# A change to a kernel

A Trainium2 kernel in raw Bass. Each change is traced through the code before it is run; then its result is given, and at the end why.

## The inputs

From the reference program:

~~~python
kernel_name = 'mk_seq_postln_d1_jaxref_r8_5dfa99'
~~~

The reference program's inputs, by name, type and shape:

~~~text
L0_attn_x: float32 [4, 1024, 128]
L0_attn_Wq: float32 [128, 128]
L0_attn_bq: float32 [128]
L0_attn_Wk: float32 [128, 128]
L0_attn_bk: float32 [128]
L0_attn_Wv: float32 [128, 128]
L0_attn_bv: float32 [128]
L0_attn_Wo: float32 [128, 128]
L0_attn_bo: float32 [128]
L0_ffn_router_prob: float32 [4, 256, 4]
L0_ffn_norm_w: float32 [128]
L0_ffn_norm_b: float32 [128]
L0_ffn_q_w: float32 [128, 128]
L0_ffn_q_b: float32 [128]
L0_ffn_k_w: float32 [128, 128]
L0_ffn_k_b: float32 [128]
L0_ffn_v_w: float32 [128, 128]
L0_ffn_v_b: float32 [128]
L0_ffn_o_w: float32 [128, 128]
L0_ffn_o_b: float32 [128]
~~~

## The kernel

This version passes the check below. Parts that the changes do not touch are left out, as marked.

~~~python
from contextlib import ExitStack
import concourse.bass as bass
from concourse import mybir
ALU = mybir.AluOpType
ACT = mybir.ActivationFunctionType
AX_X = mybir.AxisListType.X
F32 = mybir.dt.float32
BF16 = mybir.dt.bfloat16
I32 = mybir.dt.int32
P = 128
B = 4
T = 1024
D = 128
TT = T // P
EPS = 1e-5
H1 = 16
HD1 = D // H1
TOP = T // 5
HALF = TOP // 2
PAIRS = H1 // 2
H2 = 8
HD2 = D // H2
SEG = 4
K_SLOTS = (0, 1, 0, 1, 2, 0)
Q_SLOTS = (0, 0, 1, 1, 0, 2)
SLOTS = len(K_SLOTS)
ROWS = 16 * SLOTS
GUARD = 2
KR = ROWS + GUARD
VW = 32
QTS = 4
RING = 4
AHEAD = 2
SHIFTS = tuple(range(28, 0, -3)) + (0,)
ROUNDS = len(SHIFTS)
class Layer:
    def __init__(self, index):
        self.one = index == 1
        self.units = PAIRS if self.one else 2 * H2
        self.u0 = 0 if self.one else PAIRS
        self.qw = HALF if self.one else P
        self.nq = QTS * self.qw
        self.scale = HD1 ** -0.5 if self.one else D ** -0.5
        self.hd = HD1 if self.one else HD2
    def slot(self, u):
        return (u if self.one else u // 2) % RING
    def q0(self, u):
        return 0 if self.one else u % 2 * self.nq
L1, L2 = Layer(1), Layer(2)
BANK_STEPS = {"q", "k", "v", "norm", "round", "position", "at", "y", "xt", "q2", "k2", "v2", "ft", "fo"}
PREPARE = ([(0, "q", 0), (1, "q", 1), (2, "squares", 0), (2, "k", 0), (3, "k", 1), (4, "norm", 0), (5, "norm", 1)]
           + [(6 + r, "round", r) for r in range(ROUNDS)]
           + [(17 + i, "positions", i) for i in range(4)]
           + [(18, "v", 0), (19, "v", 1), (21, "position", 0)]
           + [(21 + s // 2, "spread", s) for s in range(SLOTS)])
BETWEEN_1 = [(0, "at", 0), (1, "at", 1), (2, "y", 0), (3, "y", 1), (4, "norm1", 0), (8, "norm2", 0), (12, "norm3", 0),
             (13, "xt", 0), (14, "xt", 1), (15, "q2", 0), (16, "q2", 1), (17, "k2", 0), (18, "k2", 1),
             (19, "v2", 0), (20, "v2", 1)]
BETWEEN_2 = [(0, "at", 0), (1, "at", 1), (2, "y", 0), (3, "y", 1), (4, "norm1", 0), (7, "norm2", 0), (10, "norm3", 0),
             (11, "xt", 0), (12, "xt", 1), (13, "q2", 0), (14, "q2", 1), (15, "k2", 0), (16, "k2", 1),
             (21, "v2", 0), (22, "v2", 1)]
FINISH = [(5, "ft", 0), (6, "ft", 1), (8, "fo", 0), (9, "fo", 1), (11, "norm4", 0), (14, "norm5", 0)]
SEL_VECTOR, SEL_VECTOR_ALONE = 6, 12
VECTOR_STEPS = {"first": 56, "loop1": 102, "last1": 50, "head2": 50, "loop2": 51, "last2": 47, "end": 1}
class Segment:
    def __init__(self, name, before, times, layer=None, after=None, prepare=False, between=False, finish=False):
        self.name, self.layer, self.next_layer = name, layer, after
        self.prepare, self.between, self.finish = prepare, between, finish
        self.units = n = layer.units if layer else 0
        self.slot_kt = (1, 4, 6, 7) if layer is L1 else (1, 5)
        self.slots = len(self.slot_kt)
        self.steps = {}
        for on, todo in ((prepare, PREPARE), (between, BETWEEN_1 if layer is L1 else BETWEEN_2), (finish, FINISH)):
            for slot, step, i in todo if on else ():
                self.steps.setdefault(slot, []).append((step, i))
        order = []
        if layer is None:
            order += [x for slot in sorted(self.steps) for x in self.steps[slot]]
            order += [("gather", 0), ("gather", 1), ("guard", 0)] if after else []
        for u in range(n):
            at = [self.steps.get(u * self.slots + j, []) for j in range(self.slots)]
            guard = [("guard", u + 1)] if self.has(u + 1) else []
            turn = [("turn", u - 1)] if u else []
            if layer.one:
                if u + AHEAD < n or after is L1:
                    order += [("gather", u + AHEAD)]
                order += at[0] + guard + turn + at[1] + ([("scatter", u - 1)] if u else []) + at[2] + at[3]
            else:
                order += at[0] + guard + turn + at[1]
        if layer:
            order += [("turn", n - 1)] + ([("scatter", n - 1)] if layer.one else [])
        bank = {"gather", "guard", "turn", "scatter"} | BANK_STEPS
        uses = [x for x in order if x[0] in bank]
        self.index = {key: i for i, key in enumerate(uses)}
        self.uses, self.before, self.times = len(uses), before, times
        self.after = before + times * len(uses)
    def has(self, u):
        return u < self.units or self.next_layer is not None
    def unit(self, u):
        if u < self.units:
            return self.layer, self.batch, u
        if self.next_layer is self.layer:
            return self.layer, self.batch + 1, u - self.units
        return self.next_layer, 0, u - self.units
    def loads(self, u):
        n = self.units
        if self.layer.one:
            if u + 3 < n or self.next_layer is L1:
                return [u + 3]
            return [n + 2 * (u - 6)] if u >= 6 else []
        return [u + 4] if u % 2 == 0 and self.has(u + 4) else []
    def x0(self):
        return self.it * self.uses + self.before
    def at(self, it, batch, other=None, done=None):
        self.it, self.batch, self.other, self.done = it, batch, other, done
        return self
    def x(self, *key):
        return self.it * self.uses + (self.before + self.index[key])
def segments():
    plan = [("first", 1, {"after": L1, "prepare": True}),
            ("loop1", B - 1, {"layer": L1, "after": L1, "prepare": True}),
            ("last1", 1, {"layer": L1, "after": L2, "between": True}),
            ("head2", 1, {"layer": L2, "after": L2, "between": True}),
            ("loop2", B - 2, {"layer": L2, "after": L2, "between": True, "finish": True}),
            ("last2", 1, {"layer": L2, "finish": True}),
            ("end", 1, {"finish": True})]
    out, before = [], 0
    for name, times, what in plan:
        out.append(Segment(name, before, times, **what))
        before = out[-1].after
    return out
def run(engine, body):
    first, loop1, last1, head2, loop2, last2, end = segments()
    body(first.at(0, None, 0))
    with engine.Fori(0, B - 1) as i:
        body(loop1.at(i, i, i + 1))
    body(last1.at(0, B - 1, 0))
    body(head2.at(0, 0, 1))
    with engine.Fori(0, B - 2) as i:
        body(loop2.at(i, i + 1, i + 2, i))
    body(last2.at(0, B - 1, None, B - 2))
    body(end.at(0, None, None, B - 1))
def build(nc, t_in, out):
    ctx = ExitStack()
    with ctx:
        def sb(name, shape, dt=F32):
            return ctx.enter_context(nc.sbuf_tensor(name, shape, dt))
        def ps(name, shape, dt=F32):
            return ctx.enter_context(nc.psum_tensor(name, shape, dt))
        def sem(name):
            return ctx.enter_context(nc.semaphore(name))
        def dram(name, shape, dt):
            return nc.dram_tensor(name, shape, dt, kind="Internal").ap()
        k1_dram = dram("k1_parts", (B, D, SLOTS, T), BF16)
        k2_dram = dram("k2_parts", (B, D, SLOTS, T), BF16)
        q2_dram = dram("q2_parts", (B, D, SLOTS, T), BF16)
        pos_dram = dram("positions", (B, H1, T), BF16)
        att1_dram = dram("attention1", (B, P, TT * D), F32)
        att2_dram = dram("attention2", (B, P, TT * D), F32)
# ... lines 160 to 168 left out
        ident_b = sb("ident_b", [P, P], BF16)
        same_head = sb("same_head", [P, P], BF16)
        iota_u = sb("iota_u", [P, TOP], BF16)
        iota_i = sb("iota_i", [P, TOP], I32)
        iota_p = sb("iota_p", [P, 2])
        iota_pi = sb("iota_pi", [P, 2], I32)
        lane = sb("lane", [P, 2], I32)
        digit = sb("digit", [P, ROUNDS], I32)
        ones_t = sb("ones_t", [P, T])
        xT = sb("xT", [P, T])
# ... lines 179 to 188 left out
        found = sb("found", [P, 3], I32)
        count = sb("count", [P, 2])
        count_b = sb("count_b", [P, 1], BF16)
        rest = sb("rest", [P, T])
        k_part = [sb(f"k_part{i}", [P, T], BF16) for i in range(3)]
# ... lines 194 to 210 left out
        power = sb("power", [P, TT])
        keys = sb("keys", [KR, RING, T], BF16)
        queries = sb("queries", [KR, RING, T], BF16)
        values = sb("values", [P, RING, TT * 2 * VW])
        sel = sb("sel", [P, 2, 2, TT, TOP], BF16)
        sel_t = sb("sel_t", [HALF, 2, 2, 2, T], BF16)
        pos_b = sb("pos_b", [HALF, 2, 2, T], BF16)
        probs = sb("probs", [P, RING, 512])
        mx = sb("mx", [P, 2, QTS])
        mx_rest = sb("mx_rest", [P, QTS])
        g_part = sb("g_part", [P, 2, GUARD, QTS], BF16)
        g_row = sb("g_row", [GUARD * QTS, RING, P], BF16)
        pv_sb = sb("pv_sb", [P, 2, P])
        den = sb("den", [P, QTS])
        o_sel = sb("o_sel", [HALF, QTS, HD1])
        o_rest = sb("o_rest", [HALF, QTS, HD1])
        o_part = sb("o_part", [HALF, 2, QTS, 3, HD1], BF16)
        mbank = [ps(f"mbank{i}", [P, 1024]) for i in range(2)]
        sbank = [ps(f"sbank{i}", [P, 512]) for i in range(2)]
        vbank = ps("vbank", [P, 512])
        xbank = ps("xbank", [P, 512])
        xbank_b = xbank[:, :].bitcast(BF16)
        w_in, w_zero = sem("weights_loaded"), sem("weights_zeroed")
        c_pool, c_vec, c_rdy = sem("constants_pool"), sem("constants_vector"), sem("constants_ready")
        xT_in, mid_in, fin_in_s = sem("xT_loaded"), sem("between_loaded"), sem("finish_loaded")
        n2_rdy, cnt_rdy, pos_rdy = sem("norms_ready"), sem("count_ready"), sem("positions_ready")
        pos_out = sem("positions_stored")
        qp_rdy, kp_rdy, qs_rdy = sem("q_parts_ready"), sem("k_parts_ready"), sem("q_slots_ready")
        k1_out, qk2_out = sem("k1_parts_stored"), sem("second_parts_stored")
        p_step, v_step = sem("pool_step"), sem("vector_step")
        kv_in = [sem(f"unit_loaded{i}") for i in range(RING)]
        pb_in = [sem(f"position_rows_loaded{i}") for i in range(2)]
        sel_v, sel_p, selt_v = sem("sel_vector"), sem("sel_pool"), sem("sel_t_ready")
        max_mm, max_red = sem("max_scores"), sem("max_reduced")
        gp_rdy, on_rdy = sem("guard_parts"), sem("outputs_normed")
        x_mm, x_read = sem("small_bank_written"), sem("small_bank_read")
        guard_in = [sem(f"guard_rows_loaded{i}") for i in range(RING)]
        score_mm, exp_done, pv_mm, pv_ev = sem("scores"), sem("exponentials"), sem("values_added"), sem("values_copied")
        att_out, p_var = sem("attention_stored"), sem("variance_eps")
        x1_rdy, x1_out, xh_rdy = sem("x1_ready"), sem("x1_stored"), sem("x_hat_ready")
        sd_rdy, rt_rdy = sem("variance_ready"), sem("deviation_ready")
        y_rdy, y_out = sem("output_ready"), sem("output_stored")
        p_hold, v_hold, s_hold = sem("pool_hold"), sem("vector_hold"), sem("dma_hold")
        FREE_S, FREE_M, FREE_P, FREE_V, FREE_A = 2, 2, RING, 1, 16
        def unit_no(b, L, u):
            return b * 8 + u if L.one else b * 16 + (B * 8 + u)
        def tile_no(b, L, u, kt):
            return b * (8 * TT) + (u * TT + kt) if L.one else b * (16 * TT) + ((B * 8 + u) * TT + kt)
        def qt_no(b, L, u, q):
            return b * (8 * QTS) + (u * QTS + q) if L.one else b * (16 * QTS) + ((B * 8 + u) * QTS + q)
        def kv_count(b, L, u):
            return b * 64 + 32 * (u // RING + 1) if L.one else b * 96 + (B * 64 + 48 * (u // 2 // RING + 1))
        def guard_count(b, L, u):
            return b * 64 + 32 * (u // RING + 1) if L.one else b * 128 + (B * 64 + 32 * (u // RING + 1))
        def att_stored(b, L):
            return b * 16 + (FREE_A if L.one else 16 * B + FREE_A)
        def norm_no(seg, which):
            first = {"last1": 0, "head2": 2, "loop2": 4, "last2": 2 * B, "end": 2 * B + 1}[seg.name]
            if seg.name == "loop2":
                return seg.it * 3 + (first + which)
            if seg.name in ("last2", "end"):
                return first + (B - 2)
            return first + which
        def dve_tiles(seg):
            return SEL_VECTOR_ALONE if seg.layer is None else SEL_VECTOR
        def slot_read(engine, seg, u):
            if u >= 3 and ("gather", u - 2) not in seg.index:
                engine.wait_ge(x_mm, seg.x0())
            elif u >= 2 or seg.units:
                engine.wait_ge(x_mm, seg.x("gather", u - 2) + 1)
        block = ctx.enter_context(nc.Block())
        @block.sync
        def _(sp):
            for dst, name in ((wqT, "WqT"), (wkT, "WkT"), (wvT, "WvT"), (woT, "WoT"),
                              (q2w, "q_wT"), (k2w, "k_wT"), (v2w, "v_wT")):
                sp.dma_start(dst[:, :], t_in[name]).then_inc(w_in, 16)
            for i, name in enumerate(("bq", "bv", "bo", "v_b")):
                sp.dma_start(rows[:, i, :], t_in[name]).then_inc(w_in, 16)
            for i, name in enumerate(("bk", "q_b", "k_b", "norm_w", "norm_b")):
                sp.dma_start(cols[:, i:i + 1], t_in[name]).then_inc(w_in, 16)
            sp.sem_inc(att_out, FREE_A)
# ... lines 292 to 296 left out
            def one(dram, b):
                return dram[bass.ds(b, 1)]
            def heads16(dram, b, g):
                return one(dram, b)[:, 16 * g:16 * g + 16].rearrange("b r s t -> (b r s) t")
            def tokens(dram, b):
                return one(dram, b).rearrange("b (a p) d -> (b p) a d", p=P)
            def held(sem_, value):
                sp.wait_ge(sem_, value)
                sp.sem_inc(s_hold, 1)
            def load_unit(L, b, u):
                s, g = L.slot(u), u if L.one else u // 2
                if L.one:
                    sp.dma_start(keys[0:ROWS, s, :], heads16(k1_dram, b, g)).then_inc(kv_in[s], 16)
                    sp.dma_start(values[:, s, :], v1_all[:, g].rearrange("p a b c -> p (a b c)")).then_inc(kv_in[s], 16)
                else:
                    sp.dma_start(keys[0:ROWS, s, :], heads16(k2_dram, b, g)).then_inc(kv_in[s], 16)
                    sp.dma_start(values[:, s, 0:TT * VW], v2_all[:, g].rearrange("p a b -> p (a b)")).then_inc(kv_in[s], 16)
                    sp.dma_start(queries[0:ROWS, s, :], heads16(q2_dram, b, g)).then_inc(kv_in[s], 16)
            def load_positions(b, u):
                sp.dma_start(pos_b[:, u % 2], one(pos_dram, b)[:, 2 * u:2 * u + 2].broadcast_to([HALF, 2, T]))\
                  .then_inc(pb_in[u % 2], 16)
            def guard_rows(seg, u):
                sp.wait_ge(x_read, seg.x("guard", u) + 1)
                L, b, v = seg.unit(u)
                s, q0 = L.slot(v), L.q0(v)
                for g in range(GUARD):
                    sp.dma_start(queries[ROWS + g:ROWS + g + 1, s, q0:q0 + L.nq].rearrange("p (a b) -> p a b", a=QTS),
                                 g_row[QTS * g:QTS * g + QTS, v % RING, 0:L.qw]).then_inc(guard_in[v % RING], 16)
# ... lines 325 to 348 left out
            def load_xT(seg):
                sp.dma_start(xT[:, :], one(t_in["xT"], seg.other).rearrange("b d t -> (b d) t")).then_inc(xT_in, 16)
            def store_k1(seg):
                held(kp_rdy, seg.other + 1)
                for s in range(SLOTS):
                    sp.dma_start(one(k1_dram, seg.other)[:, :, s].rearrange("b d t -> (b d) t"),
                                 k_part[K_SLOTS[s]][:, :]).then_inc(k1_out, 16)
            def store_positions(seg):
                held(pos_rdy, seg.other + 1)
                sp.dma_start(one(pos_dram, seg.other).rearrange("b h t -> (b h) t"), pos_row[0:P:8, :]).then_inc(pos_out, 16)
            def prepared(seg):
                held(k1_out, seg.other * 96 + 96)
                held(x_read, seg.x("v", 1) + 1)
            def load_between(seg):
                held(att_out, att_stored(seg.other, L1) + 16)
                for dst, src in ((x_tok[:, :, :], tokens(t_in["x"], seg.other)),
                                 (att_in[:, :, :].rearrange("p t d -> p (t d)"),
                                  one(att1_dram, seg.other).rearrange("b p n -> (b p) n"))):
                    sp.dma_start(dst, src).then_inc(mid_in, 16)
            def store_x1(seg):
                held(x1_rdy, seg.other + 1)
                sp.dma_start(one(x1_dram, seg.other).rearrange("b p n -> (b p) n"),
                             x1[:, :, :].rearrange("p t d -> p (t d)")).then_inc(x1_out, 16)
            def store_q2(seg):
                held(qp_rdy, seg.other + (B + 1))
                for s in range(SLOTS):
                    sp.dma_start(one(q2_dram, seg.other)[:, :, s].rearrange("b d t -> (b d) t"),
                                 q_part[Q_SLOTS[s]][:, :]).then_inc(qk2_out, 16)
            def store_k2(seg):
                held(kp_rdy, seg.other + (B + 1))
                for s in range(SLOTS):
                    sp.dma_start(one(k2_dram, seg.other)[:, :, s].rearrange("b d t -> (b d) t"),
                                 k_part[K_SLOTS[s]][:, :]).then_inc(qk2_out, 16)
            def projected(seg):
                held(qk2_out, seg.other * 192 + 192)
                held(x1_out, seg.other * 16 + 16)
                held(x_read, seg.x("v2", 1) + 1)
            def load_finish(seg):
                held(att_out, att_stored(seg.done, L2) + 16)
                for dst, src in ((fin_in, att2_dram), (x1_in, x1_dram)):
                    sp.dma_start(dst[:, :, :].rearrange("p t d -> p (t d)"),
                                 one(src, seg.done).rearrange("b p n -> (b p) n")).then_inc(fin_in_s, 16)
            def store_output(seg):
                held(y_rdy, seg.done + 1)
                sp.dma_start(tokens(out, seg.done), y_sb[:, :, :]).then_inc(y_out, 16)
            def output_stored(seg):
                held(y_out, seg.done * 16 + 16)
            UNIT_DMAS = {("loop1", "start"): (load_xT,), ("last1", "start"): (load_between,),
# ... lines 397 to 426 left out
        def _(pool):
            pool.memset(o2w[:, :, :], 0.0).then_inc(w_zero, 1)
            pool.memset(o2b[:, :, :], 0.0).then_inc(w_zero, 1)
            pool.memset(ident[:, :], 0.0).then_inc(c_pool, 1)
            pool.memset(same_head[:, :], 1.0).then_inc(c_pool, 1)
            pool.iota(iota_i[:, :], pattern=[[1, TOP]], base=1, channel_multiplier=0).then_inc(c_pool, 1)
            pool.iota(iota_pi[:, :], pattern=[[HALF, 2]], base=1, channel_multiplier=1).then_inc(c_pool, 1)
# ... lines 434 to 441 left out
            def split(no, src, part, rdy):
                n = no * 3
                pool.tensor_tensor(part[0][:, :], src[:, :], ones_t[:, :], ALU.mult).then_inc(p_step, 1)
                pool.wait_ge(p_step, n + 1)
                pool.tensor_tensor(rest[:, :], src[:, :], part[0][:, :], ALU.subtract).then_inc(p_step, 1)
                pool.wait_ge(p_step, n + 2)
                pool.tensor_tensor(part[1][:, :], rest[:, :], ones_t[:, :], ALU.mult).then_inc(p_step, 1)
                pool.wait_ge(p_step, n + 3)
                pool.tensor_tensor(part[2][:, :], rest[:, :], part[1][:, :], ALU.subtract).then_inc(rdy, 1)
            def split_q(seg):
                pool.wait_ge(x_read, seg.x("q", 1) + 1)
                split(seg.other * 2, q32, q_part, qp_rdy)
            def split_k(seg):
                pool.wait_ge(x_read, seg.x("k", 1) + 1)
                pool.wait_ge(qp_rdy, seg.other + 1)
                split(seg.other * 2 + 1, k32, k_part, kp_rdy)
            def split_q2(seg):
                pool.wait_ge(x_read, seg.x("q2", 1) + 1)
                split(seg.other * 2 + 2 * B, q32, q_part, qp_rdy)
            def split_k2(seg):
                pool.wait_ge(x_read, seg.x("k2", 1) + 1)
                pool.wait_ge(qp_rdy, seg.other + (B + 1))
                split(seg.other * 2 + (2 * B + 1), k32, k_part, kp_rdy)
            def sel_tiles(seg, u):
                n, v = seg.units, seg.unit(u)[2]
                if seg.prepare and u >= n:
                    pool.wait_ge(x_read, seg.x("position", 0) + 1)
                slot_read(pool, seg, u)
                pool.sem_inc(p_hold, 1)
# ... lines 471 to 475 left out
            def deviations(no):
                pool.wait_ge(sd_rdy, no + 1)
                pool.tensor_tensor(var[:, :], mv[:, :, 1], eps_t[:, :], ALU.add).then_inc(p_var, 1)
                pool.wait_ge(p_var, no + 1)
                pool.tensor_tensor(rstd[:, :], var[:, :], power[:, :], ALU.pow).then_inc(rt_rdy, 1)
# ... lines 481 to 510 left out
        def _(act):
            def exps(seg, u, kt):
                L, n = seg.layer, tile_no(seg.batch, seg.layer, u, kt)
                act.wait_ge(score_mm, n + 1)
                act.wait_ge(pv_mm, n + (1 - RING + FREE_P))
                act.activation(probs[:, kt % RING, 0:L.nq], sbank[kt % 2][:, 0:L.nq], ACT.Exp,
                               scale=L.scale).then_inc(exp_done, 1)
            def copy_queries(seg, u):
                act.wait_ge(x_mm, seg.x("gather", u) + 1)
                v = seg.unit(u)[2]
                act.activation(queries[0:ROWS, v % RING, 0:L1.nq], xbank[0:ROWS, 0:L1.nq], ACT.Copy).then_inc(x_read, 1)
            def copy_values(seg, u):
                L = seg.layer
                act.wait_ge(pv_mm, tile_no(seg.batch, L, u, TT - 1) + (1 + FREE_P))
                act.activation(pv_sb[:, u % 2, 0:L.qw], vbank[:, 0:L.qw], ACT.Copy).then_inc(pv_ev, 1)
            def halves(dst, i):
                return dst[:, 512 * i:512 * i + 512]
            def step(seg, name, i):
                if name == "spread":
                    if i == 0:
                        act.wait_ge(qp_rdy, seg.other + 1)
                    to = q_slots[:, :, :, :].rearrange("p t (g h) (x d s) -> p (t g) h x d s", h=2, x=2, s=SLOTS)
                    frm = q_part[Q_SLOTS[i]][:, :].rearrange("p (a h d) -> p a h d", h=2, d=HD1)
                    for h in range(2):
                        act.activation(to[:, :, h, h, :, i], frm[:, :, h, :], ACT.Copy).then_inc(qs_rdy, 1)
                if name not in ("q", "k", "v", "norm", "at", "xt", "q2", "k2", "v2", "ft"):
                    return
                act.wait_ge(x_mm, seg.x(name, i) + 1)
                if name == "q":
                    ins = act.activation(halves(q32, i), xbank[:, :], ACT.Copy)
                elif name == "k":
                    ins = act.activation(halves(k32, i), xbank[:, :], ACT.Identity, bias=cols[:, 0:1])
                elif name == "v":
                    if seg.layer is not None and i == 0:
                        act.wait_ge(kv_in[3], kv_count(seg.batch, L1, 7))
                        act.wait_ge(kv_in[2], kv_count(seg.batch, L1, 6))
                        act.wait_ge(kv_in[1], kv_count(seg.batch, L1, 5))
                        act.wait_ge(kv_in[0], kv_count(seg.batch, L1, 4))
                    frm = xbank[:, :].rearrange("p (t g h d) -> p g t h d", g=PAIRS, h=2, d=HD1)
                    act.activation(v1_all[:, :, 4 * i:4 * i + 4, 0, 0:HD1], frm[:, :, :, 0, :], ACT.Copy)
                    ins = act.activation(v1_all[:, :, 4 * i:4 * i + 4, 1, 0:HD1], frm[:, :, :, 1, :], ACT.Copy)
                elif name == "norm":
                    ins = act.activation(halves(norms, i), xbank[:, :], ACT.Copy)
                elif name == "at":
                    ins = act.activation(halves(tr, i), xbank[:, :], ACT.Copy)
                elif name == "xt":
                    ins = act.activation(halves(tr, i), xbank[:, :], ACT.Identity, bias=cols[:, 4:5], scale=cols[:, 3:4])
                elif name == "q2":
                    ins = act.activation(halves(q32, i), xbank[:, :], ACT.Identity, bias=cols[:, 1:2])
                elif name == "k2":
                    ins = act.activation(halves(k32, i), xbank[:, :], ACT.Identity, bias=cols[:, 2:3])
                elif name == "v2":
                    if seg.layer is L2 and i == 0:
                        for s in range(RING):
                            act.wait_ge(kv_in[s], kv_count(seg.batch, L2, 8 + 2 * s))
                    ins = act.activation(v2_all[:, :, 4 * i:4 * i + 4, 0:HD2],
                                         xbank[:, :].rearrange("p (t h d) -> p h t d", h=H2, d=HD2), ACT.Copy)
                elif name == "ft":
                    ins = act.activation(halves(fin_tr, i), xbank[:, :], ACT.Copy)
                ins.then_inc(x_read, 1)
            def slot(seg, n):
                for name, i in seg.steps.get(n, ()):
                    step(seg, name, i)
            def body(seg):
                L = seg.layer
# ... lines 576 to 582 left out
                for u in range(L.units):
                    for kt in range(TT):
                        exps(seg, u, kt)
                        if kt == 1 and u:
                            copy_values(seg, u - 1)
                        if kt == 0 and ("gather", u + AHEAD) in seg.index:
                            copy_queries(seg, u + AHEAD)
                        for j, at in enumerate(seg.slot_kt):
                            if kt == at:
                                slot(seg, u * seg.slots + j)
                copy_values(seg, L.units - 1)
# ... lines 594 to 599 left out
        def _(dve):
            STEPS = VECTOR_STEPS
            done = [0, 0]
            def own(seg, ins):
                done[1] += 1
                ins.then_inc(v_step, 1)
                dve.wait_ge(v_step, seg.it * STEPS[seg.name] + (done[0] + done[1]))
# ... lines 607 to 617 left out
            dve.wait_ge(c_pool, 8)
            dve.tensor_copy(ident_b[:, :], ident[:, :]).then_inc(c_vec, 1)
            dve.tensor_copy(iota_u[:, :], iota_i[:, :]).then_inc(c_vec, 1)
            dve.tensor_copy(iota_p[:, :], iota_pi[:, :]).then_inc(c_vec, 1)
            dve.tensor_scalar(lane[:, 1:2], lane[:, 0:1], 7, None, ALU.bitwise_and).then_inc(c_vec, 1)
            dve.wait_ge(c_vec, 14)
            for r in range(ROUNDS - 1):
                dve.tensor_scalar(digit[:, r:r + 1], lane[:, 1:2], SHIFTS[r], None, ALU.logical_shift_left).then_inc(c_vec, 1)
            dve.tensor_scalar(digit[:, ROUNDS - 1:], lane[:, 1:2], 1, None, ALU.min).then_inc(c_vec, 1)
            dve.wait_ge(c_vec, 14 + ROUNDS)
            dve.sem_inc(max_red, FREE_M)
            dve.nop().then_inc(c_rdy, 1)
            def squares(seg):
                dve.wait_ge(x_read, seg.x("q", 1) + 1)
                own(seg, dve.tensor_tensor(cum[:, :], q32[:, :], q32[:, :], ALU.mult))
                own(seg, dve.tensor_reduce(n2[:, :], cum[:, :].rearrange("p (a d) -> p a d", d=HD1), AX_X, ALU.add))
                dve.tensor_copy(n2rep[:, :, :, :].rearrange("p t h c -> p (t h) c"),
                                n2[:, :].rearrange("p (a o) -> p a o", o=1).broadcast_to([P, TT * H1, 8])).then_inc(n2_rdy, 1)
            def round_start(seg, r):
                if r == 0:
                    dve.wait_ge(x_read, seg.x("norm", 1) + 1)
                    own(seg, dve.memset(found[:, 0:1], 0))
                own(seg, dve.tensor_tensor(found[:, 1:2], found[:, 0:1], digit[:, r:r + 1], ALU.bitwise_or))
                own(seg, dve.tensor_scalar(cmp[:, :], norms[:, :], found[:, 1:2].bitcast(F32), None, ALU.is_ge,
                                           ALU.add, accum_out=count[:, 0:1]))
                dve.tensor_scalar(count_b[:, :], count[:, 0:1], TOP - 0.5, None, ALU.is_ge).then_inc(cnt_rdy, 1)
            def round_finish(seg, r):
                dve.wait_ge(x_mm, seg.x("round", r) + 1)
                dve.tensor_scalar(count[:, 1:2], xbank[:, 0:1], -1.0, float(1 << SHIFTS[r]), ALU.add, ALU.mult)\
                   .then_inc(x_read, 1)
                dve.wait_ge(x_read, seg.x("round", r) + 1)
                if r < ROUNDS - 1:
                    own(seg, dve.tensor_copy(found[:, 2:3], count[:, 1:2]))
                else:
                    own(seg, dve.tensor_scalar(found[:, 2:3], count[:, 1:2], 1.0, None, ALU.min))
                own(seg, dve.tensor_tensor(found[:, 0:1], found[:, 0:1], found[:, 2:3], ALU.bitwise_or))
            def positions(seg, part):
                limit = found[:, 0:1].bitcast(F32)
                if part == 0:
                    own(seg, dve.tensor_scalar(cmp[:, :], norms[:, :], limit, None, ALU.is_gt, ALU.add,
                                               accum_out=count[:, 0:1]))
                    own(seg, dve.tensor_scalar(count[:, 1:2], count[:, 0:1], -1.0, float(TOP), ALU.mult, ALU.add))
                    own(seg, dve.tensor_scalar(norms[:, :], norms[:, :], limit, None, ALU.is_equal))
                elif part == 1:
                    own(seg, dve.tensor_tensor_scan(cum[:, :], ones_t[:, :], norms[:, :], 0.0, ALU.mult, ALU.add))
                    own(seg, dve.scalar_tensor_tensor(norms[:, :], cum[:, :], count[:, 1:2], norms[:, :],
                                                      ALU.is_le, ALU.mult))
                elif part == 2:
                    own(seg, dve.tensor_tensor(cmp[:, :], cmp[:, :], norms[:, :], ALU.add))
                    own(seg, dve.tensor_tensor_scan(cum[:, :], ones_t[:, :], cmp[:, :], 0.0, ALU.mult, ALU.add))
                else:
                    dve.tensor_tensor(pos_row[:, :], cum[:, :], cmp[:, :], ALU.mult).then_inc(pos_rdy, 1)
            def position_columns(seg):
                dve.wait_ge(x_mm, seg.x("position", 0) + 1)
                if seg.layer is not None:
                    dve.wait_ge(sel_p, seg.batch * 8 + 8)
                dve.tensor_copy(pos_col[:, :, :], xbank_b.rearrange("p (t h c) -> p t h c", t=TT, c=8)[:, :, :, 0])\
                   .then_inc(x_read, 1)
                dve.wait_ge(x_read, seg.x("position", 0) + 1)
            def build_sel(seg, u):
                v = seg.unit(u)[2]
                slot_read(dve, seg, u)
                for i in range(dve_tiles(seg)):
                    h, t = i // TT, i % TT
                    ins = dve.tensor_scalar(sel[:, v % 2, h, t, :], iota_u[:, :], pos_col[:, t, 2 * v + h:2 * v + h + 1],
                                            None, ALU.is_equal)
                ins.then_inc(sel_v, 1)
            def build_sel_t(seg, u):
                dve.wait_ge(pb_in[u % 2], seg.batch * 64 + 16 * (u // 2 + 1))
                for h in range(2):
                    for half in range(2):
                        ins = dve.tensor_scalar(sel_t[:, u % 2, h, half, :], pos_b[:, u % 2, h, :],
                                                iota_p[0:HALF, half:half + 1], None, ALU.is_equal)
                ins.then_inc(selt_v, 1)
            def maximum(seg, u, q):
                L, b, v = seg.unit(u)
                dve.wait_ge(max_mm, qt_no(b, L, v, q) + 1)
                dve.tensor_reduce(mx[0:L.qw, v % 2, q:q + 1], mbank[q % 2][0:L.qw, :], AX_X, ALU.max).then_inc(max_red, 1)
            def guard_parts(seg, u):
                L, b, v = seg.unit(u)
                w = L.qw
                dve.wait_ge(max_red, qt_no(b, L, v, QTS - 1) + (1 + FREE_M))
                g, m = g_part[0:w, v % 2], mx[0:w, v % 2, :]
                own(seg, dve.tensor_scalar(g[:, 0, :], m, -1.0, None, ALU.mult))
                own(seg, dve.scalar_tensor_tensor(mx_rest[0:w, :], m, -1.0, g[:, 0, :], ALU.mult, ALU.subtract))
                dve.tensor_copy(g[:, 1, :], mx_rest[0:w, :]).then_inc(gp_rdy, 1)
            def guard_copy(seg, u):
                L, b, v = seg.unit(u)
                dve.wait_ge(x_mm, seg.x("guard", u) + 1)
                dve.tensor_copy(g_row[:, v % RING, 0:L.qw], xbank_b[0:GUARD * QTS, 0:L.qw]).then_inc(x_read, 1)
            def norm_outputs(seg, u):
                L, w, d = seg.layer, seg.layer.qw, seg.layer.hd
                x = seg.x("turn", u) + 1
                dve.wait_ge(x_mm, x)
                turned = xbank[0:w, 0:P].rearrange("p (g r) -> p g r", r=VW)
                own(seg, dve.reciprocal(den[0:w, :], turned[:, :, d]))
                share = den[0:w, :].rearrange("p (g o) -> p g o", o=1).broadcast_to([w, QTS, d])
                if not L.one:
                    t0, c0 = QTS * (u % 2), HD2 * (u // 2)
                    if u == 0:
                        dve.wait_ge(att_out, att_stored(seg.batch, L2))
                    dve.tensor_tensor(att[:, t0:t0 + QTS, c0:c0 + HD2], turned[:, :, 0:d], share, ALU.mult).then_inc(x_read, 1)
                    return
                dve.tensor_tensor(o_sel[:, :, :], turned[:, :, 0:d], share, ALU.mult).then_inc(x_read, 1)
                dve.wait_ge(x_read, x)
                parts = o_part[:, u % 2]
                own(seg, dve.tensor_copy(parts[:, :, 0, :], o_sel[:, :, :]))
# ... lines 725 to 727 left out
            def sum_scattered(seg, u):
                dve.wait_ge(x_mm, seg.x("scatter", u) + 1)
                if u == 0:
                    dve.wait_ge(att_out, att_stored(seg.batch, L1))
                x = xbank[:, 0:TT * 2 * 3 * HD1].rearrange("p (t h s d) -> p t h d s", t=TT, h=2, s=3)
                dve.tensor_reduce(att[:, :, 16 * u:16 * u + 8], x[:, :, 0], AX_X, ALU.add)
                dve.tensor_reduce(att[:, :, 16 * u + 8:16 * u + 16], x[:, :, 1], AX_X, ALU.add).then_inc(x_read, 1)
            def statistics(seg, src):
                for t in range(TT):
                    ins = dve.bn_stats(stats[:, t, :], src[:, t, :])
                own(seg, ins)
                dve.sem_inc(v_hold, 1)
                for t in range(TT):
                    ins = dve.bn_aggr(mv[:, t, :], stats[:, t, :])
                ins.then_inc(sd_rdy, 1)
            def normalise(no, src, dst, rdy):
                dve.wait_ge(rt_rdy, no + 1)
                for t in range(TT):
                    ins = dve.tensor_scalar(dst[:, t, :], src[:, t, :], mv[:, t, 0:1], rstd[:, t:t + 1],
                                            ALU.subtract, ALU.mult)
                ins.then_inc(rdy, 1)
# ... lines 749 to 765 left out
            def finish(seg, name, i):
# ... lines 767 to 775 left out
                elif name == "y":
                    dve.wait_ge(mid_in, seg.other * 32 + 32)
                    dve.wait_ge(x_mm, seg.x("y", i) + 1)
                    dve.tensor_tensor(zt[:, t0:t0 + 4, :].rearrange("p t d -> p (t d)"), xbank[:, :],
                                      x_tok[:, t0:t0 + 4, :].rearrange("p t d -> p (t d)"), ALU.add).then_inc(x_read, 1)
                    dve.wait_ge(x_read, seg.x("y", i) + 1)
                elif name == "fo":
                    dve.wait_ge(fin_in_s, seg.done * 32 + 32)
                    dve.wait_ge(x_mm, seg.x("fo", i) + 1)
                    dve.scalar_tensor_tensor(fin_in[:, t0:t0 + 4, :].rearrange("p t d -> p (t d)"),
                                             x1_in[:, t0:t0 + 4, :].rearrange("p t d -> p (t d)"), 2.0, xbank[:, :],
                                             ALU.mult, ALU.add).then_inc(x_read, 1)
                    dve.wait_ge(x_read, seg.x("fo", i) + 1)
            def slot(seg, n, between=()):
                for name, i in seg.steps.get(n, ()):
                    start(seg, name, i)
                for work in between:
                    work()
                for name, i in seg.steps.get(n, ()):
                    finish(seg, name, i)
# ... lines 796 to 858 left out
        def _(pe):
            def with_row(dst, lhsT, rhs, bias):
                pe.matmul(dst, lhsT, rhs, start=True, stop=False)
                return pe.matmul(dst, ones_row[:, :], bias, start=False, stop=True)
            def tile(bank, t, w=P):
                return bank[:, t * w:t * w + w]
            def small_bank(seg, *key):
                if seg.before + seg.index[key]:
                    pe.wait_ge(x_read, seg.x(*key))
            def gather(seg, u):
                small_bank(seg, "gather", u)
# ... lines 870 to 874 left out
                for h in range(2):
                    for t in range(TT):
                        ins = pe.matmul(xbank[0:ROWS, h * TOP:h * TOP + TOP], q_slots[:, t, 2 * v + h, :],
                                        sel[:, v % 2, h, t, :], start=(t == 0), stop=(t == TT - 1))
                ins.then_inc(x_mm, 1)
            def max_scores(seg, u, q, halves=(0, 1)):
                L, b, v = seg.unit(u)
                i, s = qt_no(b, L, v, q), L.slot(v)
                if 0 in halves:
                    if q == 0:
                        pe.wait_ge(kv_in[s], kv_count(b, L, v))
                        if L.one:
                            pe.wait_ge(x_read, seg.x("gather", u) + 1)
                    pe.wait_ge(max_red, i + (1 - 2 + FREE_M))
                c0 = L.q0(v) + q * L.qw
                for c in halves:
                    ins = pe.matmul(mbank[q % 2][0:L.qw, c * 512:c * 512 + 512], queries[0:ROWS, s, c0:c0 + L.qw],
                                    keys[0:ROWS, s, c * 512:c * 512 + 512], start=True, stop=True)
                if 1 in halves:
                    ins.then_inc(max_mm, 1)
            def turn_guard(seg, u):
                L, b, v = seg.unit(u)
                w = L.qw
                small_bank(seg, "guard", u)
                pe.wait_ge(gp_rdy, unit_no(b, L, v) + 1)
                pe.transpose(xbank_b[0:GUARD * QTS, 0:w], g_part[0:w, v % 2].rearrange("p a b -> p (a b)"),
                             ident_b[0:w, 0:w]).then_inc(x_mm, 1)
            def scores(seg, u, kt):
                L, b = seg.layer, seg.batch
                s, q0 = L.slot(u), L.q0(u)
                if kt == 0:
                    pe.wait_ge(guard_in[u % RING], guard_count(b, L, u))
                pe.wait_ge(exp_done, tile_no(b, L, u, kt) + (1 - 2 + FREE_S))
                pe.matmul(sbank[kt % 2][:, 0:L.nq], keys[:, s, kt * P:kt * P + P],
                          queries[:, s, q0:q0 + L.nq], start=True, stop=True).then_inc(score_mm, 1)
            def add_values(seg, u, kt):
                L, b = seg.layer, seg.batch
# ... lines 912 to 914 left out
                s, w = L.slot(u), L.qw
                for g in range(QTS):
                    c = (kt * 2 + g // 2) * VW if L.one else kt * VW
                    ins = pe.matmul(vbank[VW * g:VW * g + VW, 0:w], values[:, s, c:c + VW],
                                    probs[:, kt % RING, g * w:g * w + w], start=(kt == 0), stop=(kt == TT - 1))
                ins.then_inc(pv_mm, 1)
            def values_behind(seg, u, kt):
                if u or kt >= 2:
                    add_values(seg, u if kt >= 2 else u - 1, (kt - 2) % TT)
            def turn_outputs(seg, u):
                L, w = seg.layer, seg.layer.qw
                small_bank(seg, "turn", u)
                pe.wait_ge(pv_ev, unit_no(seg.batch, L, u) + (1 + FREE_V))
                pe.transpose(xbank[0:w, 0:P], pv_sb[:, u % 2, 0:w], ident[:, :]).then_inc(x_mm, 1)
            def scatter(seg, u):
                small_bank(seg, "scatter", u)
                pe.wait_ge(on_rdy, seg.batch * 8 + (u + 1))
                pe.wait_ge(selt_v, seg.batch * 8 + (u + 1))
                for t in range(TT):
                    for h in range(2):
                        c = (t * 2 + h) * 3 * HD1
                        for half in range(2):
                            ins = pe.matmul(xbank[:, c:c + 3 * HD1], sel_t[:, u % 2, h, half, t * P:t * P + P],
                                            o_part[:, u % 2, 2 * h + half].rearrange("p s d -> p (s d)"),
                                            start=(half == 0), stop=(half == 1))
                ins.then_inc(x_mm, 1)
            def step(seg, name, i):
                if name not in BANK_STEPS:
                    return
                small_bank(seg, name, i)
                four = range(4 * i, 4 * i + 4)
                if name == "q":
                    if i == 0:
                        pe.wait_ge(xT_in, seg.other * 16 + 16)
                    for t in four:
                        ins = with_row(tile(xbank, t % 4), tile(xT, t), wqT[:, :], rows[:, 0, :])
                elif name == "k":
                    ins = pe.matmul(xbank[:, :], wkT[:, :], tile(xT, i, 512), start=True, stop=True)
                elif name == "v":
                    for t in four:
                        ins = with_row(tile(xbank, t % 4), tile(xT, t), wvT[:, :], rows[:, 1, :])
                elif name == "norm":
                    pe.wait_ge(n2_rdy, seg.other + 1)
                    for t in four:
                        ins = pe.transpose(tile(xbank, t % 4), n2rep[:, t].rearrange("p h c -> p (h c)"), ident[:, :])
                elif name == "round":
                    pe.wait_ge(cnt_rdy, seg.other * ROUNDS + (i + 1))
                    ins = pe.matmul(xbank[:, 0:1], same_head[:, :], count_b[:, :], start=True, stop=True)
                elif name == "position":
                    pe.wait_ge(pos_rdy, seg.other + 1)
                    for t in range(TT):
                        ins = pe.transpose(tile(xbank_b, t), tile(pos_row, t), ident_b[:, :])
                elif name == "at":
                    if i == 0:
                        pe.wait_ge(mid_in, seg.other * 32 + 32)
                    for t in four:
                        ins = pe.transpose(tile(xbank, t % 4), att_in[:, t, :], ident[:, :])
                elif name == "y":
                    for t in four:
                        ins = with_row(tile(xbank, t % 4), tile(tr, t), woT[:, :], rows[:, 2, :])
                elif name == "xt":
                    pe.wait_ge(xh_rdy, seg.other + 1)
                    for t in four:
                        ins = pe.transpose(tile(xbank, t % 4), xh[:, t, :], ident[:, :])
                elif name in ("q2", "k2"):
                    w = q2w if name == "q2" else k2w
                    for e in (2 * i, 2 * i + 1):
                        m, c = D >> e, T // SEG
                        ins = pe.matmul(tile(xbank, e % 2, c), w[0:m, :], tr[0:m, e * c:e * c + c], start=True, stop=True)
                elif name == "v2":
                    for t in four:
                        m = D >> (t * SEG // TT)
                        ins = with_row(tile(xbank, t % 4), tr[0:m, t * P:t * P + P], v2w[0:m, :], rows[:, 3, :])
                elif name == "ft":
                    if i == 0:
                        pe.wait_ge(fin_in_s, seg.done * 32 + 32)
                    for t in four:
                        ins = pe.transpose(tile(xbank, t % 4), fin_in[:, t, :], ident[:, :])
                elif name == "fo":
                    for t in four:
                        e = t * SEG // TT
                        m = D >> e
                        ins = with_row(tile(xbank, t % 4), fin_tr[0:m, t * P:t * P + P], o2w[0:m, e, :], o2b[:, e, :])
                ins.then_inc(x_mm, 1)
            def slot(seg, n):
                for name, i in seg.steps.get(n, ()):
                    step(seg, name, i)
            def first_units(seg):
                for u in range(AHEAD):
                    gather(seg, u)
                for q in range(QTS):
                    max_scores(seg, 0, q)
                turn_guard(seg, 0)
                for q in range(QTS):
                    max_scores(seg, 1, q)
            def first_layer(seg):
                n = L1.units
                for u in range(n):
                    for kt in range(TT):
                        scores(seg, u, kt)
                        values_behind(seg, u, kt)
                        if kt == 0 and ("gather", u + AHEAD) in seg.index:
                            gather(seg, u + AHEAD)
                        if kt == 2:
                            turn_guard(seg, u + 1)
                        if kt == 3 and u:
                            turn_outputs(seg, u - 1)
                        if kt in (3, 4, 5, 7):
                            max_scores(seg, u + AHEAD, (3, 4, 5, 7).index(kt))
                        if kt == 5 and u:
                            scatter(seg, u - 1)
                        for j, at in enumerate(seg.slot_kt):
                            if kt == at:
                                slot(seg, u * seg.slots + j)
                values_behind(seg, n, 0)
                values_behind(seg, n, 1)
                turn_outputs(seg, n - 1)
                scatter(seg, n - 1)
            def second_layer(seg):
                n = L2.units
                for u in range(n):
                    for kt in range(TT):
                        scores(seg, u, kt)
                        values_behind(seg, u, kt)
                        if seg.has(u + AHEAD):
                            max_scores(seg, u + AHEAD, kt // 2, (kt % 2,))
                        if kt == 2 and seg.has(u + 1):
                            turn_guard(seg, u + 1)
                        if kt == 4 and u:
                            turn_outputs(seg, u - 1)
                        for j, at in enumerate(seg.slot_kt):
                            if kt == at:
                                slot(seg, u * seg.slots + j)
                values_behind(seg, n, 0)
                values_behind(seg, n, 1)
                turn_outputs(seg, n - 1)
            def body(seg):
                if seg.layer is L1:
                    first_layer(seg)
                elif seg.layer is L2:
                    second_layer(seg)
                else:
                    for n in sorted(seg.steps):
                        slot(seg, n)
                    if seg.prepare:
                        first_units(seg)
            pe.sem_inc(pv_mm, FREE_P)
            pe.wait_ge(c_rdy, 1)
            pe.wait_ge(w_in, 16 * (7 + 4 + 5 + 2 * SEG))
            run(pe, body)
_TURNED = {"WqT": "L0_attn_Wq", "WkT": "L0_attn_Wk", "WvT": "L0_attn_Wv", "WoT": "L0_attn_Wo",
           "q_wT": "L0_ffn_q_w", "k_wT": "L0_ffn_k_w", "v_wT": "L0_ffn_v_w", "o_wT": "L0_ffn_o_w"}
_ROWS = {"bq": "L0_attn_bq", "bv": "L0_attn_bv", "bo": "L0_attn_bo", "v_b": "L0_ffn_v_b", "o_b": "L0_ffn_o_b"}
_COLS = {"bk": "L0_attn_bk", "q_b": "L0_ffn_q_b", "k_b": "L0_ffn_k_b", "norm_w": "L0_ffn_norm_w",
         "norm_b": "L0_ffn_norm_b"}
def kernel(**inputs):
# ... lines 1071 to 1080 left out
    for name, a in given.items():
        a = _np.ascontiguousarray(a)
        arrays[f"in_{name}"] = a
        t_in[name] = nc.dram_tensor(f"in_{name}", a.shape, F32, kind="ExternalInput").ap()
    out = nc.dram_tensor("out", (B, T, D), F32, kind="ExternalOutput").ap()
# ... lines 1086 to 1089 left out
~~~

## The check

Each version is built for the chip and then run in the instruction-level simulator with its race detector on. The run must end, and the outputs must be finite and agree with the reference within bounds. A version can fail by a data race, a semaphore race, a deadlock, NaN or inf, wrong values, a read of memory that it has not written, or a refusal by the build. The simulator fills memory that was never written with NaN and refuses most reads of bytes that still belong to an earlier tile.

## Change 1, to the kernel above

~~~diff
--- before.py
+++ after.py
@@ -47,19 +47,20 @@
     def q0(self, u):
         return 0 if self.one else u % 2 * self.nq
 L1, L2 = Layer(1), Layer(2)
-BANK_STEPS = {"q", "k", "v", "norm", "round", "position", "at", "y", "xt", "q2", "k2", "v2", "ft", "fo"}
-PREPARE = ([(0, "q", 0), (1, "q", 1), (2, "squares", 0), (2, "k", 0), (3, "k", 1), (4, "norm", 0), (5, "norm", 1)]
-           + [(6 + r, "round", r) for r in range(ROUNDS)]
-           + [(17 + i, "positions", i) for i in range(4)]
-           + [(18, "v", 0), (19, "v", 1), (21, "position", 0)]
+BANK_STEPS = {"q", "k", "v", "norm", "position", "at", "y", "xt", "q2", "k2", "v2", "ft", "fo"}
+PREPARE = ([(1, "q", 0), (2, "q", 1), (3, "squares", 0), (3, "k", 0), (4, "k", 1), (5, "norm", 0), (6, "norm", 1)]
+           + [(7 + r, "round", r) for r in range(ROUNDS)]
+           + [(18 + i, "positions", i) for i in range(4)]
+           + [(18, "v", 0), (19, "v", 1), (22, "position", 0)]
            + [(21 + s // 2, "spread", s) for s in range(SLOTS)])
-BETWEEN_1 = [(0, "at", 0), (1, "at", 1), (2, "y", 0), (3, "y", 1), (4, "norm1", 0), (8, "norm2", 0), (12, "norm3", 0),
+BETWEEN_1 = [(2, "at", 0), (3, "at", 1), (4, "y", 0), (5, "y", 1), (6, "norm1", 0), (9, "norm2", 0), (12, "norm3", 0),
              (13, "xt", 0), (14, "xt", 1), (15, "q2", 0), (16, "q2", 1), (17, "k2", 0), (18, "k2", 1),
              (19, "v2", 0), (20, "v2", 1)]
-BETWEEN_2 = [(0, "at", 0), (1, "at", 1), (2, "y", 0), (3, "y", 1), (4, "norm1", 0), (7, "norm2", 0), (10, "norm3", 0),
+BETWEEN_2 = [(2, "at", 0), (3, "at", 1), (4, "y", 0), (5, "y", 1), (6, "norm1", 0), (8, "norm2", 0), (10, "norm3", 0),
              (11, "xt", 0), (12, "xt", 1), (13, "q2", 0), (14, "q2", 1), (15, "k2", 0), (16, "k2", 1),
              (21, "v2", 0), (22, "v2", 1)]
-FINISH = [(5, "ft", 0), (6, "ft", 1), (8, "fo", 0), (9, "fo", 1), (11, "norm4", 0), (14, "norm5", 0)]
+FINISH = [(7, "ft", 0), (8, "ft", 1), (9, "fo", 0), (10, "fo", 1), (11, "norm4", 0), (14, "norm5", 0)]
+ROUND_COL = 511
 SEL_VECTOR, SEL_VECTOR_ALONE = 6, 12
 VECTOR_STEPS = {"first": 56, "loop1": 102, "last1": 50, "head2": 50, "loop2": 51, "last2": 47, "end": 1}
 class Segment:
@@ -235,6 +236,7 @@
         xT_in, mid_in, fin_in_s = sem("xT_loaded"), sem("between_loaded"), sem("finish_loaded")
         n2_rdy, cnt_rdy, pos_rdy = sem("norms_ready"), sem("count_ready"), sem("positions_ready")
         pos_out = sem("positions_stored")
+        r_mm, r_read = sem("candidates_counted"), sem("candidates_read")
         qp_rdy, kp_rdy, qs_rdy = sem("q_parts_ready"), sem("k_parts_ready"), sem("q_slots_ready")
         k1_out, qk2_out = sem("k1_parts_stored"), sem("second_parts_stored")
         p_step, v_step = sem("pool_step"), sem("vector_step")
@@ -642,10 +644,11 @@
                                            ALU.add, accum_out=count[:, 0:1]))
                 dve.tensor_scalar(count_b[:, :], count[:, 0:1], TOP - 0.5, None, ALU.is_ge).then_inc(cnt_rdy, 1)
             def round_finish(seg, r):
-                dve.wait_ge(x_mm, seg.x("round", r) + 1)
-                dve.tensor_scalar(count[:, 1:2], xbank[:, 0:1], -1.0, float(1 << SHIFTS[r]), ALU.add, ALU.mult)\
-                   .then_inc(x_read, 1)
-                dve.wait_ge(x_read, seg.x("round", r) + 1)
+                n = seg.other * ROUNDS + (r + 1)
+                dve.wait_ge(r_mm, n)
+                dve.tensor_scalar(count[:, 1:2], xbank[:, ROUND_COL:ROUND_COL + 1], -1.0, float(1 << SHIFTS[r]),
+                                  ALU.add, ALU.mult).then_inc(r_read, 1)
+                dve.wait_ge(r_read, n)
                 if r < ROUNDS - 1:
                     own(seg, dve.tensor_copy(found[:, 2:3], count[:, 1:2]))
                 else:
@@ -939,6 +942,10 @@
                                             start=(half == 0), stop=(half == 1))
                 ins.then_inc(x_mm, 1)
             def step(seg, name, i):
+                if name == "round":
+                    pe.wait_ge(cnt_rdy, seg.other * ROUNDS + (i + 1))
+                    pe.matmul(xbank[:, ROUND_COL:ROUND_COL + 1], same_head[:, :], count_b[:, :], start=True, stop=True)\
+                      .then_inc(r_mm, 1)
                 if name not in BANK_STEPS:
                     return
                 small_bank(seg, name, i)
@@ -951,15 +958,14 @@
                 elif name == "k":
                     ins = pe.matmul(xbank[:, :], wkT[:, :], tile(xT, i, 512), start=True, stop=True)
                 elif name == "v":
+                    if i == 0:
+                        pe.wait_ge(r_read, seg.other * ROUNDS + ROUNDS)
                     for t in four:
                         ins = with_row(tile(xbank, t % 4), tile(xT, t), wvT[:, :], rows[:, 1, :])
                 elif name == "norm":
                     pe.wait_ge(n2_rdy, seg.other + 1)
                     for t in four:
                         ins = pe.transpose(tile(xbank, t % 4), n2rep[:, t].rearrange("p h c -> p (h c)"), ident[:, :])
-                elif name == "round":
-                    pe.wait_ge(cnt_rdy, seg.other * ROUNDS + (i + 1))
-                    ins = pe.matmul(xbank[:, 0:1], same_head[:, :], count_b[:, :], start=True, stop=True)
                 elif name == "position":
                     pe.wait_ge(pos_rdy, seg.other + 1)
                     for t in range(TT):
@@ -1038,7 +1044,7 @@
                         values_behind(seg, u, kt)
                         if seg.has(u + AHEAD):
                             max_scores(seg, u + AHEAD, kt // 2, (kt % 2,))
-                        if kt == 2 and seg.has(u + 1):
+                        if kt == 3 and seg.has(u + 1):
                             turn_guard(seg, u + 1)
                         if kt == 4 and u:
                             turn_outputs(seg, u - 1)
~~~

### Trace

**Step 1. The hunks in order.**
- `BANK_STEPS` loses `"round"`, so rounds leave `seg.index` and the `x_mm`/`x_read` chain on `xbank`.
- `PREPARE`, `BETWEEN_1`, `BETWEEN_2` and `FINISH` get new slots. Rounds move from 6..16 to 7..17, `position` from 21 to 22. `ROUND_COL = 511`.
- New semaphores `r_mm`, `r_read`.
- `round_finish` (VectorE) waits on `r_mm`, reads `xbank[:, 511:512]`, increments and waits on `r_read`. It no longer touches `x_mm` or `x_read`.
- PE `step`: the round matmul writes `xbank[:, 511:512]` before the `BANK_STEPS` test, without `small_bank`, and increments `r_mm`.
- PE `v`, `i == 0`: new wait `r_read >= seg.other*ROUNDS + ROUNDS`.
- The old `round` branch is removed, and its `small_bank` wait on `x_read` with it.
- `second_layer`: `turn_guard` moves from `kt == 2` to `kt == 3`.

**Step 2. Geometry.** `xbank = ps("xbank", [P, 512])` in fp32 is 2048 bytes per partition. The Trainium skill, "PSUM — Partial Sum Buffer", gives a bank as 2 KiB, so column 511 shares the bank with every other `xbank` use. That page states that two engines on one bank and quadrant collide even at disjoint columns. The round matmul has `same_head` [128,128] as its stationary operand, so it writes all four quadrants. `[128,1]` fp32 output and a VectorE PSUM read are legal operands.

**Step 3. New counters.** `SHIFTS` is 28, 25, ..., 1, 0: `ROUNDS = 11`. Batch 0 waits for 1..11, batch 1 (`loop1`, `other = 1`) for 12..22, batch 3 for 34..44. Each round gives one increment of `r_mm` and one of `r_read`, each semaphore from one engine. The `v` wait asks 11, 22, 33, 44. `seg.x` is formed from the same `uses` list on every engine, and both the `x_mm` and `x_read` increments of the round are gone, so the chain counts stay matched. The `own` calls are unchanged in number, which leaves `VECTOR_STEPS` valid.

**Step 4. Segment `first`.** No units interleave; steps run in slot order. Does round 0 collide with ScalarE's copy of `norm` 1? `round_start` holds `dve.wait_ge(x_read, seg.x("norm", 1) + 1)` before `cnt_rdy`, and PE waits on `cnt_rdy`. Round r+1's matmul waits for `cnt_rdy` from `round_start(r+1)`, which VectorE issues after `dve.wait_ge(r_read, n)` of round r. After round 10, `v` 0 waits `r_read >= 11`. The calls in `start` and part of `finish` are left out. On the printed lines `first` is ordered.

**Step 5. Segment `loop1`, slot map.** `slot_kt = (1, 4, 6, 7)`, slot = 4u + j. Round 0 is slot 7 (u=1, kt=7). Rounds 1..4 are slots 8..11 (u=2, kt=1, 4, 6, 7). Round 10 is slot 17 (u=4, kt=4). PE's stream for u=2, with `xbank` uses:
- kt=0: `gather(4)`, columns 0..407 (`h*TOP`, `TOP = 204`), partitions 0..95
- kt=1: round 1 matmul, column 511
- kt=2: `turn_guard(3)`
- kt=3: `turn_outputs(1)`
- kt=4: round 2 matmul
- kt=5: `scatter(1)`
- kt=6, 7: rounds 3, 4

**Step 6. Round 1's matmul against ScalarE's `copy_queries(4)`.** ScalarE reads `xbank[0:ROWS, 0:L1.nq]` after `x_mm >= x("gather", 4) + 1`. Before the change `small_bank` made the next matmul wait `x_read >= seg.x("round", r)`, which covered this copy. Now the matmul's only wait is `cnt_rdy`, from VectorE. Is the copy ordered by another PE wait? Between the gather and the round PE runs `scores(2, 1)`, waiting `exp_done >= tile_no + (1 - 2 + FREE_S)` = tile_no + 1. Where `exp_done` is pre-incremented is left out; with the offset `FREE_S = 2` the wait means the exp of tile n−2, here (u=1, kt=7), which ScalarE issues before `copy_queries(4)` at (u=2, kt=0). `add_values` (its waits are left out) at that point handles tile (1, 7) as well. The wait `x_read >= x("gather", u) + 1` in `max_scores` comes only at kt=3. `round_start(1)` waits on `x_read` only `if r == 0`. No printed line orders the PE write of column 511 after the ScalarE read of the same bank.

**Step 7. The read of round 0 against `gather(4)`.** `round_finish(0)` reads column 511 after `r_mm >= 12`. PE next runs `scores(2, 0)`, `values_behind`, then `gather(4)` with `small_bank`: `x_read >= x("gather", 4)`, met by the previous chain use, `scatter` 0 (slot 6 holds `norm` 1, and the order for u=1 is guard, turn, at[1], scatter, at[2], at[3], so the last chain use is in fact `norm` 1). That increment is ScalarE's copy of `norm` 1, which precedes round 0 altogether. Gather's own further waits are left out, so this pair stays open; a wait on `sel_v` there might or might not follow the read.

**Step 8. The read of round 1 against `turn_guard(3)`.** This function is printed whole. It waits `x_read >= x("guard", 3)`, met by `copy_queries(4)`, and `gp_rdy`, from `guard_parts(3)`. PE never waits on `r_read` here. Whether VectorE issues `guard_parts(3)` after `round_finish(1)` lies in left-out lines. Likewise `scatter(1)` at kt=5 waits on `x_read`, `on_rdy` and `selt_v` only. The single `r_read` wait on PE stands before `v` 0 alone.

**Step 9. Written-bits.** The round matmul has `start=True` and clears the bank's bits, not data. PE issues it between whole groups (`gather`, `scatter` and `with_row` finish their `stop` first), and that page states matmuls start and complete in program order. No partial sum is broken. Other uses between rounds stop short of column 511: gather at 408, scatter at 384, turn at 128. Values would survive if the conflict were ignored.

**Step 10. Moved slots.** In `loop2` slot 8 holds `norm2`, `ft` 1; slot 10 `norm3`, `fo` 1; bank steps keep the order at, y, ft, fo, xt, the same on all engines through `seg.steps`. `position` now sits at slot 22, kt=6 of u=5, still before `gather(8)` at u=6. The DMA schedule `UNIT_DMAS` and the pool body are left out, so a hang from them cannot be formed here. `turn_guard` at kt=3 stays after `at[0]` (kt=1) and before `turn` (kt=4), matching `order += at[0] + guard + turn + at[1]`.

**Step 11. Forecast.** The build has legal operands and no growth in memory. Counters match, and `first` is ordered. In the first trip of `loop1` the rounds use `xbank` outside the chain: the clearest pair is round 1's matmul against ScalarE's `copy_queries(4)`, unordered in the program on every schedule, and steps 7 and 8 add possible earlier or later pairs of the same kind. A hang from unseen schedules ranks lower. The expected failure is a PSUM bank conflict on `xbank`.

Verdict before the run: it fails with a data race (chance of passing: 12 in 100).

### Result

The version failed with a data race.

~~~text
PsumBankConflict: PSUM bank conflict (core 0): PE WRITE(xbank) and the earlier DVE READ(xbank) both use PSUM bank 7, partitions 0-31, and nothing orders them: the earlier instruction is DVE instruction #204 and engine PE is only synchronized with DVE instructions through #202.
Prior Instruction I-4146 : DVE TensorScalarPtr wait:S[candidates_counted]>=R[DVE_tmp_4143] out=[dt.float32@count_set+1:[[2, 128], [1, 1]]] in=[dt.float32@xbank_set+511:[[512, 128], [1, 1]], -1, 268435456] op0=AluOpType.add reverse0=False op1=AluOpType.mult reverse1=False apply_transpose=False is_tensor_scalar_addr=False is_scalar_tensor_tensor=False is_tensor_tensor_scan=False negate_second_output=False  update:S[candidates_read]++1
Current Instruction I-7319 :  PE Matmult wait:S[sel_pool]>=R[PE_tmp_7315] out=[dt.float32@xbank_set:[[512, 96], [1, 204]]] in=[dt.bfloat16@sel_set:[[6528, 128], [1, 204]], dt.bfloat16@q_slots_set+768:[[12288, 128], [1, 96]]] start_tensor_calc=True stop_tensor_calc=False tile_size=(128, 128) tile_position=(0, 0) 
~~~

## Trying a fix

Step 7 names this pair. `q_slots_set+768` is 8 × 96, hence `gather(4)`, PE I-7319 writing 96 × 204; DVE I-4146, #204, reads column 511. PE knows DVE only through #202. Steps 6 and 8 name the sibling pairs: both directions between rounds and chain uses need waits.

~~~diff
--- before.py
+++ after.py
@@ -866,7 +866,11 @@
             def tile(bank, t, w=P):
                 return bank[:, t * w:t * w + w]
+            last_use, last_round = [], []
             def small_bank(seg, *key):
+                if last_round:
+                    pe.wait_ge(r_read, seg.other * ROUNDS + (last_round.pop() + 1))
                 if seg.before + seg.index[key]:
                     pe.wait_ge(x_read, seg.x(*key))
+                last_use[:] = [key]
             def gather(seg, u):
                 small_bank(seg, "gather", u)
@@ -945,6 +949,8 @@
                 if name == "round":
                     pe.wait_ge(cnt_rdy, seg.other * ROUNDS + (i + 1))
+                    pe.wait_ge(x_read, seg.x(*last_use[0]) + 1)
                     pe.matmul(xbank[:, ROUND_COL:ROUND_COL + 1], same_head[:, :], count_b[:, :], start=True, stop=True)\
                       .then_inc(r_mm, 1)
+                    last_round[:] = [i]
                 if name not in BANK_STEPS:
                     return
~~~

Each round matmul waits until the preceding chain use is read, and the next chain use waits for the latest `r_read`, so `xbank` has one user at a time. Every round follows `norm` 1 and precedes a chain use in its own segment, so both counts exist. The same dependencies held before the change. The remaining risk is the moved slots against left-out schedules: `position` at slot 22 may come too late for the build of the next tiles, or a DMA may hang. Chance of passing: 72 in 100.

The patched version passed the check.

The pass bears out the cause. The patch cures the fault: the next chain use waits for the read of the round, and each round for the read of the use before it. What it gives up is the overlap of rounds with that chain; `r_mm`, `r_read` and the moved slots stay. The wait before `v` 0 is now redundant. The forecast's fear for slot 22 did not come true. The two new waits were not tested apart, and the patched version was not run on a chip.

## Why change 1 failed

The rule comes from the Trainium skill, "PSUM — Partial Sum Buffer": two engines are kept apart by bank and quadrant, not by address. In the original kernel the read ended in `.then_inc(x_read, 1)` and had an index in the chain, so the gather's `small_bank` covered it.

A chip is exposed: by that page an overlap raises `PSUM_COLLISION` (status 1004) and the reader can get wrong data; not run.

The trace in hindsight. The forecast was right. Step 2 gave the rule and step 7 the reported pair, but step 7 left it open on gather's left-out waits; the result shows that they do not cover the read. Step 7's "previous chain use, `scatter` 0" is false; it is `norm` 1, as corrected in place. Step 11 led with step 6's pair, which comes one tile later (kt=1 against kt=0). Its "unordered in the program on every schedule" rested on the left-out VectorE body and `add_values` waits, and no run tested it. Step 8's pairs were not tested alone either; the patched version orders them all through `last_use` and `last_round`. Step 4 rested on left-out lines and likely held. Step 9's "Values would survive" holds only for the written-bits and the columns; on a chip a colliding read can return wrong data.

To carry over. When a step leaves the semaphore chain that guards a shared PSUM bank, list the next and the previous user of the same bank and quadrant on each other engine and find the wait for each pair. A private column in the same bank and quadrant replaces no wait.
